# Four-layer image network: capsule routing, spline convolution, attention, circular convolution

A Trainium2 kernel in Tile, and a series of changes to it. Each change is traced through the code, then its result is given.

The kernel runs four layers in turn, each preceded by a statistics pass, and passes activations through the DRAM tiles `x1`, `x2` and `x3`. `layer0` convolves two image rows per tile on TensorE and then runs capsule routing: squash, agreement logits, softmax and a weighted sum, shared among TensorE, VectorE and ScalarE. Its tiles are generators, a new one started every `APART` turns, so that at most two are in flight and the two-slot buffers alternate between them. `layer1` applies a cubic-spline convolution over a ring of three basis strips, `layer2` computes attention per image and channel, and `layer3` applies nine convolution taps with wrapped edges. All semaphores come from the framework's dependency tracking, and each pool tag in SBUF or PSUM has a fixed number of slots.

## The inputs

The reference program's inputs, by name, type and shape:

~~~text
x: float32 [8, 16, 256, 256]
L0_conv_weights: float32 [3, 3, 16, 8, 16]
L1_conv_base_weight: float32 [16, 16, 9, 9]
L1_conv_spline_weight: float32 [16, 16, 9, 9, 8]
L1_conv_spline_scaler: float32 [16, 16, 9, 9]
L1_conv_bias_weight: float32 [16]
L2_conv_Wq: float32 [256, 256]
L2_conv_bq: float32 [256]
L2_conv_Wk: float32 [256, 256]
L2_conv_bk: float32 [256]
L2_conv_Wv: float32 [256, 256]
L2_conv_bv: float32 [256]
L3_conv_weight: float32 [16, 16, 3, 3]
~~~

## The kernel

This version passes the check below.

~~~python
from contextlib import ExitStack
import numpy as np
import concourse.bass as bass
import concourse.tile as tile
from concourse import mybir
from concourse._compat import with_exitstack
F32 = mybir.dt.float32
AF = mybir.ActivationFunctionType
ALU = mybir.AluOpType
AX = mybir.AxisListType
PSUM = bass.MemoryType.PSUM
DRAM = bass.MemoryType.DRAM
B, C, H, W = 8, 16, 256, 256
P = 128
WP = W + 2
GRID_H = 0.4
EPS = 1e-5
APART = 5
_CONST = {}
def _consts():
    p = np.arange(P)
    hi, lo = p // 16, p % 16
    q = np.arange(64)
    sel = np.stack([a * 8 + hi[:, None] == q[None, :] for a in range(8)], 1)
    fold = np.stack([k * 16 + lo[:, None] == q[None, :] for k in range(4)], 1)
    unfold = np.zeros((P, 4, P), np.float32)
    unfold[:64] = fold.transpose(2, 1, 0)
    parts = {
        "ident": np.eye(P),
        "pair": 0.5 * (p[:, None] // 2 == p[None, :] // 2),
        "group": (lo[:, None] // 2 == lo[None, :] // 2) / 16.0,
        "same_lo": lo[:, None] == lo[None, :],
        "ones": np.ones((P, P)),
        "mean": np.full((P, P), 1.0 / P),
        "hi8": hi[:, None] == np.arange(8)[None, :],
        "row0": p[:, None] == np.arange(16)[None, :],
        "fold": fold.reshape(P, 4 * 64),
        "unfold": unfold.reshape(P, 4 * P),
        "sel": sel.reshape(P, 8 * 64),
        "centre": -(hi[:, None] - 3.5),
    }
    at = 0
    cols = []
    for name, a in parts.items():
        a = np.asarray(a, np.float32)
        _CONST[name] = (at, a.shape[1])
        at += a.shape[1]
        cols.append(a)
    return np.ascontiguousarray(np.concatenate(cols, 1))
def _embedding():
    n = 256
    pos = np.arange(C * n, dtype=np.float32)[:, None]
    step = np.float32(-(np.log(10000.0) / n))
    div = np.exp(np.arange(0, n, 2, dtype=np.float32) * step).astype(np.float32)
    ang = (pos * div).astype(np.float32)
    emb = np.zeros((C * n, n), np.float32)
    emb[:, 0::2] = np.sin(ang)
    emb[:, 1::2] = np.cos(ang)
    emb = emb.reshape(C, 2, P, 2, 8, 16)
    return np.ascontiguousarray(emb.transpose(2, 1, 0, 4, 3, 5)).reshape(P, 2, C, n)
def _layout(w0, bw, sw, sc, bias, wq, bq, wk, bk, wv, bv, w3):
    w0 = w0.reshape(3, 3, C, P)
    l0 = np.zeros((4, 2, C, 2, 2, P), np.float32)
    for j in range(2):
        for kh in range(3):
            l0[j + kh, 0, :, j, 0] = w0[kh, 0]
            l0[j + kh, 1, :, j, 0] = w0[kh, 1]
            l0[j + kh, 0, :, j, 1] = w0[kh, 2]
    l0 = l0.reshape(P, 4 * P)
    sw = sw.transpose(4, 1, 2, 3, 0).reshape(P, 81 * C)
    sc = np.broadcast_to(sc.transpose(1, 2, 3, 0).reshape(1, C, 81 * C), (8, C, 81 * C)).reshape(P, 81 * C)
    bt = bw.transpose(1, 2, 3, 0).reshape(C, 9, 3, 3, C)
    main = np.zeros((8, C, 9, 3, 8, C), np.float32)
    halo = np.zeros((2, C, 9, 3, 8, C), np.float32)
    for ro in range(8):
        for dh in range(3):
            ri = ro + dh - 1
            if 0 <= ri < 8:
                main[ri, :, :, :, ro] = bt[:, :, dh]
            else:
                halo[int(ri == 8), :, :, :, ro] = bt[:, :, dh]
    main = main.reshape(P, 9 * 3 * P)
    halo = halo.reshape(32, 9 * 3 * P)
    b1 = np.tile(bias, 8).reshape(P, 1)
    qk = np.concatenate([wq.T, wk.T], 1).reshape(2, P, 512).transpose(1, 0, 2)
    v = wv.T.reshape(2, P, 256).transpose(1, 0, 2)
    bqk = np.broadcast_to(np.concatenate([bq, bk]), (P, 512))
    b2v = bv.reshape(2, P).T
    l3 = np.zeros((B, C, 9, B, C), np.float32)
    for dh in range(3):
        for dw in range(3):
            for b in range(B):
                l3[b, :, dh * 3 + dw, b] = w3[:, :, 2 - dh, 2 - dw].T
    l3 = l3.reshape(P, 9 * P)
    made = dict(l0=l0, sw=sw, sc=sc, main=main, halo=halo, b1=b1, qk=qk, v=v, bqk=bqk, b2v=b2v, l3=l3)
    return {k: np.ascontiguousarray(a, np.float32) for k, a in made.items()}
class _Net:
    def __init__(self, ctx, tc, d, out):
        self.tc, self.nc, self.d, self.out = tc, tc.nc, d, out
        self.const = ctx.enter_context(tc.tile_pool(name="const", bufs=1))
        self.dram = ctx.enter_context(tc.tile_pool(name="scratch", bufs=1, space=DRAM))
        nc = self.nc
        nc.scalar.preload_act_table_set("natural_log_exp_and_others")
        n = d["consts"].shape[1]
        ct = self.const.tile([P, n], F32, name="ct")
        nc.sync.dma_start(out=ct, in_=d["consts"])
        self.k = {name: ct[:, at : at + w] for name, (at, w) in _CONST.items()}
        self.x1 = self.dram.tile([B, 8, C, 32, W], F32, name="x1")
        self.x2 = [self.dram.tile([16, 8, C, 16, 2, 16], F32, name=f"x2_{b}") for b in range(B)]
        self.x3 = self.dram.tile([P, 2, 16, 8, W], F32, name="x3")
    def rstd(self, pool, var, name):
        nc = self.nc
        n = var.shape[1]
        v = pool.tile([P, n], F32, name=f"{name}_v")
        nc.vector.tensor_scalar(v, var, EPS, None, ALU.add)
        r = pool.tile([P, n], F32, name=f"{name}_r")
        nc.scalar.activation(r, v, AF.Ln)
        nc.scalar.activation(r, r, AF.Exp, scale=-0.5)
        t = pool.tile([P, n], F32, name=f"{name}_t")
        nc.vector.tensor_tensor(t, r, r, ALU.mult)
        nc.vector.tensor_tensor(t, t, v, ALU.mult)
        nc.vector.tensor_scalar(t, t, -0.5, 1.5, ALU.mult, ALU.add)
        nc.vector.tensor_tensor(r, r, t, ALU.mult)
        return r
    def combine(self, pool, psum, avg, mean, var, name):
        nc = self.nc
        n = mean.shape[1]
        ps = psum.tile([P, n], F32, name=f"{name}_pm", tag="gn")
        nc.tensor.matmul(ps, avg, mean, start=True, stop=True)
        m = pool.tile([P, n], F32, name=f"{name}_m")
        nc.vector.tensor_copy(m, ps)
        e = pool.tile([P, n], F32, name=f"{name}_e")
        nc.vector.tensor_tensor(e, mean, m, ALU.subtract)
        nc.vector.tensor_tensor(e, e, e, ALU.mult)
        nc.vector.tensor_tensor(e, e, var, ALU.add)
        ps2 = psum.tile([P, n], F32, name=f"{name}_pv", tag="gn")
        nc.tensor.matmul(ps2, avg, e, start=True, stop=True)
        return m, self.rstd(pool, ps2, name)
    def by_channel(self, pool, psum, m, r, name):
        nc = self.nc
        dg = pool.tile([P, 2, 8], F32, name=f"{name}_dg")
        nc.vector.tensor_scalar(dg[:, 0, :], self.k["hi8"], m, None, ALU.mult)
        nc.vector.tensor_scalar(dg[:, 1, :], self.k["hi8"], r, None, ALU.mult)
        ps = psum.tile([P, 2, 8], F32, name=f"{name}_pb", tag="gn")
        nc.tensor.matmul(ps, self.k["same_lo"], dg, start=True, stop=True)
        out = self.const.tile([P, 2, 8], F32, name=f"{name}_bc")
        nc.vector.tensor_copy(out, ps)
        return out
    def stats_bc(self, st, name):
        nc, tc = self.nc, self.tc
        with tc.tile_pool(name=f"{name}_sb", bufs=1) as pool, tc.tile_pool(
            name=f"{name}_ps", bufs=1, space=PSUM
        ) as psum:
            mv = pool.tile([P, 2], F32, name=f"{name}_mv")
            nc.vector.bn_aggr(mv, st.rearrange("p n s -> p (n s)"))
            m, r = self.combine(pool, psum, self.k["pair"], mv[:, 0:1], mv[:, 1:2], name)
            return self.by_channel(pool, psum, m, r, name)
    def stats0(self):
        nc, tc = self.nc, self.tc
        x = self.d["x"].rearrange("b c h w -> (b c) (h w)")
        n, cols = 16, 4096
        with tc.tile_pool(name="s0", bufs=3) as pool, tc.tile_pool(name="s0s", bufs=1) as one:
            st = one.tile([P, n * 8, 6], F32, name="st0")
            for i in range(n):
                t = pool.tile([P, cols], F32, name="xs")
                nc.sync.dma_start(out=t, in_=x[:, i * cols : (i + 1) * cols])
                for j in range(8):
                    nc.vector.bn_stats(st[:, i * 8 + j, :], t[:, j * 512 : (j + 1) * 512])
            return self.stats_bc(st, "g0")
    def squash(self, pool, psum, s, name):
        nc = self.nc
        sq = pool.tile([P, 512], F32, name="sq", tag="q_sq")
        nc.scalar.activation(sq, s, AF.Square)
        n2 = psum.tile([64, P], F32, name="n2", tag="n2", bufs=2)
        fold = self.k["fold"].rearrange("p (k m) -> p k m", k=4)
        for k in range(4):
            nc.tensor.matmul(n2, fold[:, k, :], sq[:, k * P : (k + 1) * P], start=k == 0, stop=k == 3)
        m = pool.tile([64, P], F32, name="m", tag="q_m")
        nc.vector.tensor_scalar(m, n2, 1e-18, None, ALU.max)
        f = pool.tile([64, P], F32, name="f", tag="q_f")
        nc.scalar.activation(f, m, AF.Ln)
        nc.scalar.activation(f, f, AF.Exp, scale=0.5)
        r = pool.tile([64, P], F32, name="r", tag="q_r")
        nc.vector.reciprocal(r, f)
        nc.vector.tensor_tensor(r, r, m, ALU.mult)
        nc.vector.tensor_tensor(f, f, r, ALU.add)
        nc.vector.tensor_scalar(m, m, 2.0, 2.0, ALU.mult, ALU.add)
        nc.vector.reciprocal(m, m)
        nc.vector.tensor_tensor(f, f, m, ALU.mult)
        fb = psum.tile([P, 512], F32, name="fb", tag="n2", bufs=2)
        unfold = self.k["unfold"].rearrange("p (k m) -> p k m", k=4)
        for k in range(4):
            nc.tensor.matmul(fb[:, k * P : (k + 1) * P], unfold[:64, k, :], f, start=True, stop=True)
        p = pool.tile([P, 512], F32, name=name, tag=f"q_{name}")
        nc.vector.tensor_tensor(p, s, fb, ALU.mult)
        return p
    def route(self, pools, v, p, name):
        nc = self.nc
        big, small, psum = pools
        bc = p.unsqueeze(1).to_broadcast([P, 8, 512])
        pr = big.tile([P, 8, 512], F32, name="pr", tag="big")
        nc.vector.tensor_tensor(pr, v, bc, ALU.mult)
        pl = psum.tile([64, 512], F32, name="pl", tag="cv", bufs=3)
        sel = self.k["sel"].rearrange("p (a m) -> p a m", a=8)
        for a in range(8):
            nc.tensor.matmul(pl, sel[:, a, :], pr[:, a, :], start=a == 0, stop=a == 7)
        ls = small.tile([64, 512], F32, name="ls")
        nc.scalar.copy(ls, pl)
        yield
        lg = psum.tile([P, 4, 8, 8], F32, name="lg", tag="lg", bufs=2)
        for k in range(4):
            nc.tensor.transpose(
                lg[:, k].rearrange("p a b -> p (a b)"), ls[:, k * P : (k + 1) * P], self.k["ident"][:64, :64]
            )
        mx = small.tile([P, 4, 8], F32, name="mx")
        nc.vector.tensor_reduce(mx, lg.rearrange("p k a b -> p k b a"), AX.X, ALU.max)
        e = small.tile([P, 4, 8, 8], F32, name="e")
        nc.vector.tensor_tensor(e, lg, mx.unsqueeze(2).to_broadcast([P, 4, 8, 8]), ALU.subtract)
        nc.scalar.activation(e, e, AF.Exp)
        sm = small.tile([P, 4, 8], F32, name="sm")
        nc.vector.tensor_reduce(sm, e.rearrange("p k a b -> p k b a"), AX.X, ALU.add)
        nc.vector.reciprocal(sm, sm)
        nc.vector.tensor_tensor(e, e, sm.unsqueeze(2).to_broadcast([P, 4, 8, 8]), ALU.mult)
        rt = psum.tile([64, 512], F32, name="rt", tag="rt", bufs=1)
        for k in range(4):
            nc.tensor.transpose(
                rt[:, k * P : (k + 1) * P], e[:, k].rearrange("p a b -> p (a b)"), self.k["ident"]
            )
        rs = small.tile([64, 512], F32, name="rs")
        nc.scalar.copy(rs, rt)
        rd = self.dram.tile([8, 8, 512], F32, name="rd", bufs=3)
        nc.sync.dma_start(out=rd.rearrange("a b x -> (a b) x"), in_=rs)
        wv = big.tile([P, 8, 512], F32, name="wv", tag="big")
        for b in range(B):
            nc.sync.dma_start(
                out=wv[b * 16 : b * 16 + 16], in_=rd[:, b, :].unsqueeze(0).to_broadcast([16, 8, 512])
            )
        yield
        nc.vector.tensor_tensor(wv, wv, v, ALU.mult)
        nc.vector.tensor_tensor(wv[:, 0:4], wv[:, 0:4], wv[:, 4:8], ALU.add)
        nc.vector.tensor_tensor(wv[:, 0:2], wv[:, 0:2], wv[:, 2:4], ALU.add)
        s = small.tile([P, 512], F32, name=name)
        nc.vector.tensor_tensor(s, wv[:, 0], wv[:, 1], ALU.add)
        yield
        return s
    def layer0(self, bc, tiles=range(128)):
        nc, tc = self.nc, self.tc
        x = self.d["x"]
        xf = x.rearrange("b c h w -> (b c) (h w)")
        with ExitStack() as st:
            one = st.enter_context(tc.tile_pool(name="l0_one", bufs=1))
            io = st.enter_context(tc.tile_pool(name="l0_io", bufs=2))
            big = st.enter_context(tc.tile_pool(name="l0_big", bufs=3))
            small = st.enter_context(tc.tile_pool(name="l0_small", bufs=2))
            psum = st.enter_context(tc.tile_pool(name="l0_ps", bufs=1, space=PSUM))
            w = one.tile([P, 2, 2, P], F32, name="w0")
            nc.sync.dma_start(out=w.rearrange("p j k m -> p (j k m)"), in_=self.d["l0"])
            stats = self.const.tile([P, 128, 6], F32, name="st1")
            mean = bc[:, 0, :].unsqueeze(2)
            rstd = bc[:, 1, :].unsqueeze(2)
            ring = []
            for i in range(3):
                t = one.tile([P, 8, WP], F32, name=f"raw{i}")
                nc.vector.tensor_copy(t, mean.to_broadcast([P, 8, WP]))
                ring.append(t)
            def load(i):
                h = 2 * i
                raw = ring[i % 3]
                for r in range(4):
                    row = h - 1 + r
                    if not 0 <= row < H:
                        at = slice(r * 32, r * 32 + 32)
                        nc.vector.tensor_copy(raw[at], mean[at].to_broadcast([32, 8, WP]))
                        continue
                    for dx in range(2):
                        at = r * 32 + dx * 16
                        nc.sync.dma_start(
                            out=raw[at : at + 16, :, 1 - dx : 1 - dx + W],
                            in_=x[:, :, row, :].rearrange("a c w -> c a w"),
                        )
                res = io.tile([P, 512], F32, name="res", bufs=4)
                nc.sync.dma_start(out=res, in_=xf[:, h * W : h * W + 512])
                xn = io.tile([P, 8, WP], F32, name="xn")
                nc.gpsimd.tensor_tensor(xn, raw, mean.to_broadcast([P, 8, WP]), ALU.subtract)
                nc.gpsimd.tensor_tensor(xn, xn, rstd.to_broadcast([P, 8, WP]), ALU.mult)
                x4 = io.tile([P, 4, WP], F32, name="x4")
                nc.gpsimd.tensor_tensor(x4, xn[:, 0:4], xn[:, 4:8], ALU.add)
                nc.gpsimd.tensor_tensor(x4[:, 0:2], x4[:, 0:2], x4[:, 2:4], ALU.add)
                nc.gpsimd.tensor_tensor(x4[:, 0], x4[:, 0], x4[:, 1], ALU.add)
                return xn, x4, res
            tiles = list(tiles)
            loaded = {tiles[0]: load(tiles[0])}
            def one_tile(i):
                h = 2 * i
                if i + 1 in tiles:
                    loaded[i + 1] = load(i + 1)
                xn, x4, res = loaded.pop(i)
                v = big.tile([P, 8, 512], F32, name="v", bufs=2)
                for j in range(2):
                    for a in range(0, 8, 2):
                        cv = psum.tile([P, 2, W], F32, name="cv", tag="cv", bufs=3)
                        for k in range(2):
                            nc.tensor.matmul(
                                cv,
                                w[:, j, k, :],
                                xn[:, a : a + 2, 2 * k : 2 * k + W],
                                start=k == 0,
                                stop=k == 1,
                            )
                        nc.scalar.copy(v[:, a : a + 2, j * W : (j + 1) * W], cv)
                    yield
                ms = psum.tile([P, 2, W], F32, name="ms", tag="n2", bufs=2)
                for j in range(2):
                    for k in range(2):
                        nc.tensor.matmul(
                            ms[:, j],
                            w[:, j, k, :],
                            x4[:, 0, 2 * k : 2 * k + W],
                            start=k == 0,
                            stop=k == 1,
                        )
                s1 = small.tile([P, 512], F32, name="s1")
                nc.scalar.activation(s1, ms.rearrange("p j w -> p (j w)"), AF.Copy, scale=0.125)
                pools = (big, small, psum)
                p1 = self.squash(small, psum, s1, "p1")
                yield
                s2 = yield from self.route(pools, v, p1, "s2")
                p2 = self.squash(small, psum, s2, "p2")
                nc.vector.tensor_tensor(p2, p2, p1, ALU.add)
                yield
                s3 = yield from self.route(pools, v, p2, "s3")
                p3 = self.squash(small, psum, s3, "p3")
                y = io.tile([P, 512], F32, name="y")
                nc.vector.tensor_tensor(y, p3, res, ALU.add)
                nc.vector.bn_stats(stats[:, i, :], y)
                for b in range(B):
                    nc.sync.dma_start(
                        out=self.x1[b, h % 8 : h % 8 + 2, :, h // 8, :].rearrange("r c w -> c r w"),
                        in_=y[b * 16 : b * 16 + 16].rearrange("c (r w) -> c r w", r=2),
                    )
            going = []
            todo = list(tiles)
            turn = 0
            while todo or going:
                if todo and turn % APART == 0:
                    going.append(one_tile(todo.pop(0)))
                turn += 1
                going = [g for g in going if next(g, "end") != "end"]
            return stats
    def layer1(self, bc, images=range(B), strips=range(16)):
        nc, tc = self.nc, self.tc
        with ExitStack() as st:
            one = st.enter_context(tc.tile_pool(name="l1_one", bufs=1))
            tw = one.tile([P, 10, 3, 8, C], F32, name="tw")
            wm = one.tile([P, 3, P], F32, name="wm")
            wh = one.tile([32, 3, P], F32, name="wh")
            with tc.tile_pool(name="l1_w", bufs=1) as pool:
                sw = pool.tile([P, 9, 9 * C], F32, name="sw")
                nc.sync.dma_start(out=sw.rearrange("p m f -> p (m f)"), in_=self.d["sw"])
                sc = pool.tile([P, 9, 9 * C], F32, name="sc")
                nc.sync.dma_start(out=sc.rearrange("p m f -> p (m f)"), in_=self.d["sc"])
                main = pool.tile([P, 9, 3 * P], F32, name="main")
                nc.sync.dma_start(out=main.rearrange("p m f -> p (m f)"), in_=self.d["main"])
                halo = pool.tile([32, 9, 3 * P], F32, name="halo")
                nc.sync.dma_start(out=halo.rearrange("p m f -> p (m f)"), in_=self.d["halo"])
                nc.vector.tensor_tensor(sw, sw, sc, ALU.mult)
                ws = pool.tile([P, 3, 3, C], F32, name="ws")
                wf = ws.rearrange("p h w o -> p (h w o)")
                nc.vector.tensor_reduce(wf, sw.rearrange("p m f -> p f m"), AX.X, ALU.add)
                nc.vector.tensor_scalar(wf, wf, 1.0 / 6.0, None, ALU.mult)
                nc.vector.memset(tw, 0.0)
                for dh in range(3):
                    for ro in range(8):
                        nc.vector.tensor_copy(tw[:, ro + dh, :, ro, :], ws[:, dh])
                nc.vector.tensor_reduce(
                    wm.rearrange("p w m -> p (w m)"), main.rearrange("p m f -> p f m"), AX.X, ALU.add
                )
                nc.vector.tensor_reduce(
                    wh.rearrange("p w m -> p (w m)"), halo.rearrange("p m f -> p f m"), AX.X, ALU.add
                )
            io = st.enter_context(tc.tile_pool(name="l1_io", bufs=2))
            mid = st.enter_context(tc.tile_pool(name="l1_mid", bufs=2))
            psum = st.enter_context(tc.tile_pool(name="l1_ps", bufs=3, space=PSUM))
            b1 = one.tile([P, 1], F32, name="b1")
            nc.sync.dma_start(out=b1, in_=self.d["b1"])
            sd = one.tile([P, 8], F32, name="sd")
            nc.vector.tensor_scalar(sd, bc[:, 1, :], 1.0 / GRID_H, None, ALU.mult)
            bd = one.tile([P, 8], F32, name="bd")
            nc.vector.tensor_tensor(bd, bc[:, 0, :], sd, ALU.mult)
            nc.vector.tensor_scalar(bd, bd, -1.0, self.k["centre"], ALU.mult, ALU.add)
            def bases(pool, out, d):
                shape = list(d.shape)
                e2 = pool.tile(shape, F32, name="e2")
                nc.vector.tensor_scalar(e2, d, 2.0, 2.0, ALU.min, ALU.subtract)
                e1 = pool.tile(shape, F32, name="e1")
                nc.vector.tensor_scalar(e1, d, 1.0, 1.0, ALU.min, ALU.subtract)
                q = pool.tile(shape, F32, name="q")
                nc.scalar.activation(q, e2, AF.Square)
                nc.scalar.activation(d, e1, AF.Square, scale=2.0)
                nc.vector.tensor_tensor(q, q, e2, ALU.mult)
                nc.gpsimd.tensor_tensor(d, d, e1, ALU.mult)
                nc.vector.tensor_tensor(out, d, q, ALU.subtract)
            d0 = one.tile([P, 1], F32, name="d0")
            nc.scalar.activation(d0, self.k["centre"], AF.Abs)
            z0 = one.tile([P, 1], F32, name="z0")
            bases(one, z0, d0)
            zrow = one.tile([P, WP], F32, name="zrow")
            nc.vector.tensor_copy(zrow, z0.to_broadcast([P, WP]))
            ring = []
            for i in range(3):
                t = one.tile([P, 8, 2, WP], F32, name=f"bases{i}")
                for col in (0, WP - 1):
                    nc.vector.tensor_copy(
                        t[:, :, :, col : col + 1].rearrange("p r k o -> p (r k) o"),
                        z0.unsqueeze(1).to_broadcast([P, 16, 1]),
                    )
                ring.append(t)
            sring = []
            for i in range(2):
                s = one.tile([P, 2, WP], F32, name=f"silu{i}")
                nc.vector.memset(s, 0.0)
                hs = one.tile([32, 2, WP], F32, name=f"halo{i}")
                nc.vector.memset(hs, 0.0)
                sring.append((s, hs))
            stats = self.const.tile([P, 8, 16, 6], F32, name="st2")
            def silu(out, raw, b, n):
                z = io.tile([n, 2, W], F32, name=f"z{n}")
                nc.vector.tensor_scalar(z, raw, bc[:n, 0, b : b + 1], bc[:n, 1, b : b + 1], ALU.subtract, ALU.mult)
                g = io.tile([n, 2, W], F32, name=f"g{n}")
                nc.scalar.activation(g, z, AF.Sigmoid)
                nc.vector.tensor_tensor(out, z, g, ALU.mult)
            def spline_strip(b, j):
                t = ring[j % 3]
                for half in range(2):
                    rs = slice(half * 4, half * 4 + 4)
                    raw = io.tile([P, 4, 2, W], F32, name="rep")
                    for s in range(8):
                        nc.sync.dma_start(
                            out=raw[s * 16 : s * 16 + 16],
                            in_=self.x1[b, rs, :, 2 * j : 2 * j + 2, :].rearrange("r c k w -> c r k w"),
                        )
                    d = mid.tile([P, 4, 2, W], F32, name="d")
                    nc.scalar.activation(d, raw, AF.Abs, bias=bd[:, b : b + 1], scale=sd[:, b : b + 1])
                    bases(mid, t[:, rs, :, 1 : 1 + W], d)
            def conv_strip(b, j):
                cur = ring[j % 3]
                up = ring[(j - 1) % 3][:, 7, 1, :] if j else zrow
                down = ring[(j + 1) % 3][:, 0, 0, :] if j < 15 else zrow
                res = io.tile([P, 2, W], F32, name="res1")
                nc.sync.dma_start(
                    out=res, in_=self.x1[b, :, :, 2 * j : 2 * j + 2, :].rearrange("r c k w -> (r c) k w")
                )
                hr = io.tile([32, 2, W], F32, name="hr")
                if j in (0, 15):
                    nc.vector.tensor_copy(hr, bc[:32, 0, b : b + 1].unsqueeze(1).to_broadcast([32, 2, W]))
                k0 = int(j == 0)
                nc.sync.dma_start(out=hr[0:16, k0:], in_=self.x1[b, 7, :, 2 * j - 1 + k0 : 2 * j + 1, :])
                k1 = 2 - int(j == 15)
                nc.sync.dma_start(out=hr[16:32, :k1], in_=self.x1[b, 0, :, 2 * j + 1 : 2 * j + 1 + k1, :])
                s, hs = sring[j % 2]
                silu(s[:, :, 1 : 1 + W], res, b, P)
                silu(hs[:, :, 1 : 1 + W], hr, b, 32)
                ps = psum.tile([P, 2, W], F32, name="ps")
                first = True
                for rr in range(8):
                    for dx in range(3):
                        nc.tensor.matmul(
                            ps,
                            tw[:, rr + 1, dx].rearrange("p r o -> p (r o)"),
                            cur[:, rr, :, dx : dx + W],
                            start=first,
                            stop=False,
                        )
                        first = False
                for k, rr, src in ((0, 0, up), (1, 0, cur[:, 7, 0, :]), (0, 9, cur[:, 0, 1, :]), (1, 9, down)):
                    for dx in range(3):
                        nc.tensor.matmul(
                            ps[:, k],
                            tw[:, rr, dx].rearrange("p r o -> p (r o)"),
                            src[:, dx : dx + W],
                            start=False,
                            stop=False,
                        )
                for dx in range(3):
                    nc.tensor.matmul(ps, wh[:, dx, :], hs[:, :, dx : dx + W], start=False, stop=False)
                for dx in range(3):
                    nc.tensor.matmul(ps, wm[:, dx, :], s[:, :, dx : dx + W], start=False, stop=dx == 2)
                y = io.tile([P, 16, 2, 16], F32, name="y1")
                for k in range(2):
                    nc.vector.scalar_tensor_tensor(
                        y[:, :, k, :],
                        ps[:, k].rearrange("p (n j) -> p n j", j=16),
                        b1,
                        res[:, k].rearrange("p (n j) -> p n j", j=16),
                        ALU.add,
                        ALU.add,
                    )
                nc.vector.bn_stats(stats[:, b, j, :], y.rearrange("p n k j -> p (n k j)"))
                nc.sync.dma_start(
                    out=self.x2[b][j].rearrange("r c n k j -> (r c) (n k j)"),
                    in_=y.rearrange("p n k j -> p (n k j)"),
                )
            for b in images:
                spline_strip(b, 0)
                for j in strips:
                    if j < 15:
                        spline_strip(b, j + 1)
                    conv_strip(b, j)
            return stats
    def stats2(self, st):
        nc, tc = self.nc, self.tc
        with tc.tile_pool(name="g2_sb", bufs=1) as pool, tc.tile_pool(name="g2_ps", bufs=1, space=PSUM) as psum:
            mv = pool.tile([P, 2, 8], F32, name="g2_mv")
            for b in range(B):
                nc.vector.bn_aggr(mv[:, :, b], st[:, b].rearrange("p n s -> p (n s)"))
            m, r = self.combine(pool, psum, self.k["group"], mv[:, 0], mv[:, 1], "g2")
            dg = pool.tile([P, 2, 8, 16], F32, name="g2_dg")
            for i, t in enumerate((m, r)):
                nc.vector.tensor_tensor(
                    dg[:, i],
                    self.k["row0"].unsqueeze(1).to_broadcast([P, 8, 16]),
                    t.unsqueeze(2).to_broadcast([P, 8, 16]),
                    ALU.mult,
                )
            ps = psum.tile([P, 256], F32, name="g2_pb", tag="gn")
            nc.tensor.matmul(ps, self.k["ones"], dg.rearrange("p i b c -> p (i b c)"), start=True, stop=True)
            out = self.const.tile([P, 2, 8, 16], F32, name="g2_bc")
            nc.vector.tensor_copy(out.rearrange("p i b c -> p (i b c)"), ps)
            return out
    def layer2(self, bc, images=range(B), channels=range(C)):
        nc, tc = self.nc, self.tc
        with ExitStack() as st:
            one = st.enter_context(tc.tile_pool(name="l2_one", bufs=1))
            load = st.enter_context(tc.tile_pool(name="l2_load", bufs=2))
            mid = st.enter_context(tc.tile_pool(name="l2_mid", bufs=2))
            psum = st.enter_context(tc.tile_pool(name="l2_ps", bufs=2, space=PSUM))
            wqk = one.tile([P, 2, 512], F32, name="wqk")
            nc.sync.dma_start(out=wqk, in_=self.d["qk"])
            wv = one.tile([P, 2, 256], F32, name="wv2")
            nc.sync.dma_start(out=wv, in_=self.d["v"])
            bqk = one.tile([P, 512], F32, name="bqk")
            nc.sync.dma_start(out=bqk, in_=self.d["bqk"])
            bv = one.tile([P, 2], F32, name="bv")
            nc.sync.dma_start(out=bv, in_=self.d["b2v"])
            emb = one.tile([P, 2, C, 256], F32, name="emb")
            nc.sync.dma_start(out=emb, in_=self.d["emb"])
            stats = self.const.tile([P, P, 6], F32, name="st3")
            for b in images:
                x2 = self.x2[b]
                pt = load.tile([P, 2, 8, C, 32], F32, name="pt")
                for hn in range(16):
                    at = hn % 8 * 16
                    nc.sync.dma_start(
                        out=pt[at : at + 16, hn // 8].rearrange("n r c f -> n (r c) f"),
                        in_=x2[hn].rearrange("r c n k j -> n (r c) (k j)"),
                    )
                for c in channels:
                    if c % 8 == 0:
                        res = load.tile([P, 8, 16, 2, 16], F32, name="res2")
                        nc.sync.dma_start(
                            out=res.rearrange("p c n k j -> p (c n k j)"),
                            in_=x2[:, :, c : c + 8].rearrange("h r c n k j -> (h r) (c n k j)"),
                        )
                    self.attend(mid, psum, b, c, pt, res, emb, wqk, wv, bqk, bv, bc, stats)
            return stats
    def attend(self, mid, psum, b, c, pt, res, emb, wqk, wv, bqk, bv, bc, stats):
        nc = self.nc
        t = mid.tile([P, 2, 8, 32], F32, name="t")
        nc.vector.tensor_scalar(
            t, pt[:, :, :, c, :], bc[:, 0, b, c : c + 1], bc[:, 1, b, c : c + 1], ALU.subtract, ALU.mult
        )
        t = t.rearrange("p h r f -> p h (r f)")
        nc.gpsimd.tensor_tensor(t, t, emb[:, :, c, :], ALU.add)
        qk = mid.tile([P, 2, 512], F32, name="qk")
        for k in range(2):
            ps = psum.tile([P, 512], F32, name="pqk")
            for n in range(2):
                nc.tensor.matmul(ps, t[:, n, k * P : (k + 1) * P], wqk[:, n, :], start=n == 0, stop=n == 1)
            nc.vector.tensor_tensor(qk[:, k, :], ps, bqk, ALU.add)
        pv = psum.tile([P, 2, 256], F32, name="pv")
        vt = mid.tile([P, 2, 2, 2, 8, 8], F32, name="vt")
        for k in range(2):
            for n in range(2):
                nc.tensor.matmul(pv[:, k], wv[:, n, k * P : (k + 1) * P], t[:, n, :], start=n == 0, stop=n == 1)
        for k in range(2):
            src = pv[:, k].rearrange("p (r i o s) -> p o i r s", r=8, i=2, o=2)
            for o in range(2):
                nc.scalar.activation(vt[:, k, o], src[:, o], AF.Identity, bias=bv[:, k : k + 1])
        ps = psum.tile([P, 2, 256], F32, name="psc")
        for k in range(2):
            for n in range(2):
                nc.tensor.matmul(
                    ps[:, k],
                    qk[:, n, 256 + k * P : 256 + (k + 1) * P],
                    qk[:, n, 0:256],
                    start=n == 0,
                    stop=n == 1,
                )
        a = mid.tile([P, 2, 256], F32, name="a")
        nc.scalar.activation(a, ps, AF.Sigmoid, scale=1.0 / 16.0)
        po = psum.tile([P, 2, 256], F32, name="po")
        for o in range(2):
            for k in range(2):
                nc.tensor.matmul(
                    po[:, o], vt[:, k, o].rearrange("p i r s -> p (i r s)"), a[:, k, :], start=k == 0, stop=k == 1
                )
        y = mid.tile([P, 2, 16, 16], F32, name="y2", bufs=3)
        nc.vector.tensor_tensor(
            y,
            po.rearrange("p o (n j) -> p o n j", j=16),
            res[:, c % 8].rearrange("p n k j -> p k n j"),
            ALU.add,
        )
        y = y.rearrange("p o n j -> p o (n j)")
        i = b * C + c
        nc.vector.bn_stats(stats[:, i, :], y.rearrange("p o w -> p (o w)"))
        nc.sync.dma_start(out=self.x3[i].rearrange("k h r w -> (h r) k w"), in_=y)
    def stats3(self, st):
        nc, tc = self.nc, self.tc
        with tc.tile_pool(name="g3_sb", bufs=1) as pool, tc.tile_pool(name="g3_ps", bufs=1, space=PSUM) as psum:
            mv = pool.tile([P, 2, P], F32, name="g3_mv")
            for i in range(P):
                nc.vector.bn_aggr(mv[:, :, i], st[:, i])
            pm = psum.tile([P, P], F32, name="g3_pm0", tag="gn")
            nc.tensor.matmul(pm, self.k["mean"], mv[:, 0], start=True, stop=True)
            e = pool.tile([P, P], F32, name="g3_e0")
            nc.vector.tensor_tensor(e, mv[:, 0], pm, ALU.subtract)
            nc.vector.tensor_tensor(e, e, e, ALU.mult)
            nc.vector.tensor_tensor(e, e, mv[:, 1], ALU.add)
            own = pool.tile([P, 2], F32, name="g3_own")
            for i, a in enumerate((mv[:, 0], e)):
                pc = psum.tile([P, 1], F32, name="g3_pc", tag="gn")
                nc.tensor.matmul(pc, a, self.k["mean"][:, 0:1], start=True, stop=True)
                nc.vector.tensor_copy(own[:, i : i + 1], pc)
            m, r = self.combine(pool, psum, self.k["pair"], own[:, 0:1], own[:, 1:2], "g3")
            out = self.const.tile([P, 2], F32, name="g3_out")
            nc.vector.tensor_copy(out[:, 0:1], m)
            nc.vector.tensor_copy(out[:, 1:2], r)
            return out
    def layer3(self, mr, strips=range(16)):
        nc, tc = self.nc, self.tc
        out = self.out.rearrange("b c h w -> (b c) h w")
        with ExitStack() as st:
            one = st.enter_context(tc.tile_pool(name="l3_one", bufs=1))
            io = st.enter_context(tc.tile_pool(name="l3_io", bufs=2))
            psum = st.enter_context(tc.tile_pool(name="l3_ps", bufs=4, space=PSUM))
            w = one.tile([P, 9, P], F32, name="w3")
            nc.sync.dma_start(out=w.rearrange("p t m -> p (t m)"), in_=self.d["l3"])
            for hn in strips:
                xs = io.tile([P, 18, W], F32, name="x3s")
                nc.sync.dma_start(out=xs[:, 0, :], in_=self.x3[:, 1, (hn - 1) % 16, 7, :])
                nc.sync.dma_start(
                    out=xs[:, 1:17, :].rearrange("p (k r) w -> p k (r w)", k=2),
                    in_=self.x3[:, :, hn].rearrange("p k r w -> p k (r w)"),
                )
                nc.sync.dma_start(out=xs[:, 17, :], in_=self.x3[:, 0, (hn + 1) % 16, 0, :])
                xn = io.tile([P, 18, WP], F32, name="x3n")
                nc.vector.tensor_scalar(xn[:, :, 1 : 1 + W], xs, mr[:, 0:1], mr[:, 1:2], ALU.subtract, ALU.mult)
                nc.vector.tensor_copy(xn[:, :, 0:1], xn[:, :, W : W + 1])
                nc.vector.tensor_copy(xn[:, :, WP - 1 : WP], xn[:, :, 1:2])
                y = io.tile([P, 16, W], F32, name="y3")
                for r in range(0, 16, 2):
                    ps = psum.tile([P, 2, W], F32, name="p3s")
                    for tap in range(9):
                        dh, dw = tap // 3, tap % 3
                        nc.tensor.matmul(
                            ps,
                            w[:, tap, :],
                            xn[:, r + dh : r + dh + 2, dw : dw + W],
                            start=tap == 0,
                            stop=tap == 8,
                        )
                    nc.vector.tensor_tensor(y[:, r : r + 2, :], ps, xs[:, r + 1 : r + 3, :], ALU.add)
                nc.sync.dma_start(out=out[:, hn * 16 : hn * 16 + 16, :], in_=y)
@with_exitstack
def net_kernel(ctx: ExitStack, tc: tile.TileContext, d: dict, out: bass.AP):
    net = _Net(ctx, tc, d, out)
    st = net.layer0(net.stats0())
    st = net.layer1(net.stats_bc(st, "g1"))
    st = net.layer2(net.stats2(st))
    net.layer3(net.stats3(st))
def _arrays(
    x,
    L0_conv_weights,
    L1_conv_base_weight,
    L1_conv_spline_weight,
    L1_conv_spline_scaler,
    L1_conv_bias_weight,
    L2_conv_Wq,
    L2_conv_bq,
    L2_conv_Wk,
    L2_conv_bk,
    L2_conv_Wv,
    L2_conv_bv,
    L3_conv_weight,
):
    made = _layout(
        *map(
            np.asarray,
            (
                L0_conv_weights,
                L1_conv_base_weight,
                L1_conv_spline_weight,
                L1_conv_spline_scaler,
                L1_conv_bias_weight,
                L2_conv_Wq,
                L2_conv_bq,
                L2_conv_Wk,
                L2_conv_bk,
                L2_conv_Wv,
                L2_conv_bv,
                L3_conv_weight,
            ),
        )
    )
    return {"x": np.ascontiguousarray(x), "consts": _consts(), "emb": _embedding(), **made}
def kernel(**inputs):
    import concourse.bacc as bacc
    from concourse.bass_utils import run_bass_kernel_spmd
    nc = bacc.Bacc("TRN2", target_bir_lowering=False, num_devices=1)
    arrays, d = {}, {}
    for name, a in _arrays(**inputs).items():
        arrays[f"in_{name}_dram"] = a
        d[name] = nc.dram_tensor(f"in_{name}_dram", a.shape, F32, kind="ExternalInput").ap()
    out = nc.dram_tensor("out_0_dram", (B, C, H, W), F32, kind="ExternalOutput").ap()
    with tile.TileContext(nc) as tc:
        net_kernel(tc, d, out)
    r = run_bass_kernel_spmd(nc, [arrays], core_ids=[0])
    return r.results[0]["out_0_dram"]
~~~

## The check

Each version is built for the chip and then run in the instruction-level simulator with its race detector on. The run must end, and the outputs must be finite and agree with the reference within bounds. A version can fail by a data race (a PSUM bank conflict among them), a semaphore race, a deadlock, NaN or inf, wrong values, a read of memory that it has not written, or a refusal by the build. The simulator fills memory that was never written with NaN and refuses most reads of bytes that still belong to an earlier tile. Tile gives a tile its slot at its first write; tiles of one tag take their slots in the order in which the code first writes them, while other ready work may be reordered; a deadlock over slots is found when the kernel is built.

## Change 1, to the kernel above

~~~diff
--- before.py
+++ after.py
@@ -171,28 +171,16 @@
         nc = self.nc
         sq = pool.tile([P, 512], F32, name="sq", tag="q_sq")
         nc.scalar.activation(sq, s, AF.Square)
-        n2 = psum.tile([64, P], F32, name="n2", tag="n2", bufs=2)
-        fold = self.k["fold"].rearrange("p (k m) -> p k m", k=4)
-        for k in range(4):
-            nc.tensor.matmul(n2, fold[:, k, :], sq[:, k * P : (k + 1) * P], start=k == 0, stop=k == 3)
-        m = pool.tile([64, P], F32, name="m", tag="q_m")
-        nc.vector.tensor_scalar(m, n2, 1e-18, None, ALU.max)
-        f = pool.tile([64, P], F32, name="f", tag="q_f")
-        nc.scalar.activation(f, m, AF.Ln)
-        nc.scalar.activation(f, f, AF.Exp, scale=0.5)
-        r = pool.tile([64, P], F32, name="r", tag="q_r")
-        nc.vector.reciprocal(r, f)
-        nc.vector.tensor_tensor(r, r, m, ALU.mult)
-        nc.vector.tensor_tensor(f, f, r, ALU.add)
-        nc.vector.tensor_scalar(m, m, 2.0, 2.0, ALU.mult, ALU.add)
-        nc.vector.reciprocal(m, m)
-        nc.vector.tensor_tensor(f, f, m, ALU.mult)
-        fb = psum.tile([P, 512], F32, name="fb", tag="n2", bufs=2)
-        unfold = self.k["unfold"].rearrange("p (k m) -> p k m", k=4)
-        for k in range(4):
-            nc.tensor.matmul(fb[:, k * P : (k + 1) * P], unfold[:64, k, :], f, start=True, stop=True)
+        n2 = psum.tile([P, 512], F32, name="n2", tag="n2", bufs=2)
+        nc.tensor.matmul(n2, self.k["same_lo"], sq, start=True, stop=True)
+        nc.vector.tensor_scalar(sq, n2, 1e-18, None, ALU.max)
+        f = pool.tile([P, 512], F32, name="f", tag="q_f")
+        nc.scalar.activation(f, sq, AF.Ln)
+        nc.scalar.activation(sq, sq, AF.Ln, bias=1.0)
+        nc.vector.scalar_tensor_tensor(f, f, 0.5, sq, ALU.mult, ALU.subtract)
+        nc.scalar.activation(f, f, AF.Exp)
         p = pool.tile([P, 512], F32, name=name, tag=f"q_{name}")
-        nc.vector.tensor_tensor(p, s, fb, ALU.mult)
+        nc.vector.tensor_tensor(p, s, f, ALU.mult)
         return p
     def route(self, pools, v, p, name):
         nc = self.nc
~~~

In `squash`, this change replaces the `fold`/`unfold` matmuls and the reciprocal chain with one `same_lo` matmul into a full-width `n2`, then two `Ln`, a combine and an `Exp`. Two things are to be checked: whether `same_lo` and the log form give every partition the factor the old chain gave, and whether each read of `sq` completes before `sq` is overwritten in place.

`same_lo[p, q]` is 1 where `lo` agrees, so the matmul gives `n2[q, x]` the sum of `sq[p, x]` over the eight partitions that share q's `lo`. The `fold` matmuls formed that sum in row `k * 16 + lo`, and `unfold` sent the row to every partition with that `lo`. With m the sum clamped at 1e-18, the old chain yields 2·sqrt(m) / (2m + 2). The new one yields exp(0.5·ln m − ln(m + 1)), which is also sqrt(m) / (1 + m), and both logarithms are finite. Every partition gets the same factor. At 512 fp32 columns `n2` fills one 2 KiB bank, the size of its slot.

`nc.vector.tensor_scalar(sq, n2, 1e-18, None, ALU.max)` reads `n2`, which exists only once the matmul has consumed the squares in `sq`. The first `Ln` reads the clamped `sq` into `f`. The second overwrites `sq` element for element on the same engine, ordered behind that read by a tracked dependency. The combine then reads `f` and `sq`, and `Exp` follows it on `f`. No read of `sq` meets a later value.

Verdict: it passes the check.

Result: the version passed the check.

## Change 2, on top of change 1

~~~diff
--- before.py
+++ after.py
@@ -173,11 +173,14 @@
         nc.scalar.activation(sq, s, AF.Square)
         n2 = psum.tile([P, 512], F32, name="n2", tag="n2", bufs=2)
         nc.tensor.matmul(n2, self.k["same_lo"], sq, start=True, stop=True)
-        nc.vector.tensor_scalar(sq, n2, 1e-18, None, ALU.max)
+        nn = pool.tile([P, 512], F32, name="nn", tag="q_nn")
+        nc.vector.tensor_scalar(nn, n2, 1e-18, None, ALU.max)
+        l1 = pool.tile([P, 512], F32, name="l1", tag="q_l1")
+        nc.scalar.activation(l1, nn, AF.Ln)
+        l2 = pool.tile([P, 512], F32, name="l2", tag="q_l2")
+        nc.scalar.activation(l2, nn, AF.Ln, bias=1.0)
         f = pool.tile([P, 512], F32, name="f", tag="q_f")
-        nc.scalar.activation(f, sq, AF.Ln)
-        nc.scalar.activation(sq, sq, AF.Ln, bias=1.0)
-        nc.vector.scalar_tensor_tensor(f, f, 0.5, sq, ALU.mult, ALU.subtract)
+        nc.vector.scalar_tensor_tensor(f, l1, 0.5, l2, ALU.mult, ALU.subtract)
         nc.scalar.activation(f, f, AF.Exp)
         p = pool.tile([P, 512], F32, name=name, tag=f"q_{name}")
         nc.vector.tensor_tensor(p, s, f, ALU.mult)
~~~

In `squash`, this change gives the clamped norm and the two logarithms tiles of their own, `nn`, `l1` and `l2`, instead of reusing `sq` and `f`. Two things are to be checked: whether `l1` and `l2` both take `nn` unaltered and enter the combine in the right roles, and whether the three added tags fit in SBUF beside everything else live in `layer0`.

`nn` is written once, by the clamp, and both `Ln` activations only read it: `l1` takes ln(m) and `l2`, with `bias=1.0`, takes ln(m + 1). The combine computes 0.5·`l1` − `l2`, and `Exp` makes that sqrt(m) / (1 + m). The roles are right.

For space, the Trainium skill's page "SBUF — State Buffer" leaves 224 − 16 = 208 KiB per partition, 212,992 bytes. `const` stays open throughout: 8292 bytes of `ct`, three statistics tiles of 3072 and 1160 of small results, 18,668 in all. `l0_one` takes 2048 + 3 × 8256 = 26,816. `l0_io` takes 4 × 2048 + 2 × (8256 + 4128 + 2048) = 37,056. `l0_big` takes 5 × 16,384 = 81,920. That leaves at most 48,532.

`l0_small` has two slots per tag. Thirteen tags are 2048 bytes wide: `q_sq`, `q_nn`, `q_l1`, `q_l2`, `q_f`, three `q_p`, `s1`, `s2`, `s3`, `ls` and `rs`. With `mx`, `e` and `sm` adding 1280, the pool needs 2 × 27,904 = 55,808 bytes. It cannot be placed, and the build stops at `l0_small`.

Verdict: the build refuses it.

Result: the version was refused by the build.

~~~text
ValueError: Not enough space for pool "l0_small" with 54.5 kb per partition, max_allocated=0 in MemoryType.SB. There was 47.1875 kb per partition left
  Pool allocated at kernel.py:245
  line 718, in kernel: net_kernel(tc, d, out)
~~~

## Change 3, on top of change 1

~~~diff
--- before.py
+++ after.py
@@ -21,10 +21,9 @@
     p = np.arange(P)
     hi, lo = p // 16, p % 16
     q = np.arange(64)
-    sel = np.stack([a * 8 + hi[:, None] == q[None, :] for a in range(8)], 1)
-    fold = np.stack([k * 16 + lo[:, None] == q[None, :] for k in range(4)], 1)
-    unfold = np.zeros((P, 4, P), np.float32)
-    unfold[:64] = fold.transpose(2, 1, 0)
+    sel = np.zeros((P, 8, P), np.float32)
+    for a in range(8):
+        sel[:64, a] = q[:, None] == a * 8 + hi[None, :]
     parts = {
         "ident": np.eye(P),
         "pair": 0.5 * (p[:, None] // 2 == p[None, :] // 2),
@@ -34,9 +33,7 @@
         "mean": np.full((P, P), 1.0 / P),
         "hi8": hi[:, None] == np.arange(8)[None, :],
         "row0": p[:, None] == np.arange(16)[None, :],
-        "fold": fold.reshape(P, 4 * 64),
-        "unfold": unfold.reshape(P, 4 * P),
-        "sel": sel.reshape(P, 8 * 64),
+        "sel": sel.reshape(P, 8 * P),
         "centre": -(hi[:, None] - 3.5),
     }
     at = 0
@@ -173,11 +170,14 @@
         nc.scalar.activation(sq, s, AF.Square)
         n2 = psum.tile([P, 512], F32, name="n2", tag="n2", bufs=2)
         nc.tensor.matmul(n2, self.k["same_lo"], sq, start=True, stop=True)
-        nc.vector.tensor_scalar(sq, n2, 1e-18, None, ALU.max)
+        nn = pool.tile([P, 512], F32, name="nn", tag="q_nn")
+        nc.vector.tensor_scalar(nn, n2, 1e-18, None, ALU.max)
+        l1 = pool.tile([P, 512], F32, name="l1", tag="q_l1")
+        nc.scalar.activation(l1, nn, AF.Ln)
+        l2 = pool.tile([P, 512], F32, name="l2", tag="q_l2")
+        nc.scalar.activation(l2, nn, AF.Ln, bias=1.0)
         f = pool.tile([P, 512], F32, name="f", tag="q_f")
-        nc.scalar.activation(f, sq, AF.Ln)
-        nc.scalar.activation(sq, sq, AF.Ln, bias=1.0)
-        nc.vector.scalar_tensor_tensor(f, f, 0.5, sq, ALU.mult, ALU.subtract)
+        nc.vector.scalar_tensor_tensor(f, l1, 0.5, l2, ALU.mult, ALU.subtract)
         nc.scalar.activation(f, f, AF.Exp)
         p = pool.tile([P, 512], F32, name=name, tag=f"q_{name}")
         nc.vector.tensor_tensor(p, s, f, ALU.mult)
@@ -188,18 +188,13 @@
         bc = p.unsqueeze(1).to_broadcast([P, 8, 512])
         pr = big.tile([P, 8, 512], F32, name="pr", tag="big")
         nc.vector.tensor_tensor(pr, v, bc, ALU.mult)
-        pl = psum.tile([64, 512], F32, name="pl", tag="cv", bufs=3)
-        sel = self.k["sel"].rearrange("p (a m) -> p a m", a=8)
-        for a in range(8):
-            nc.tensor.matmul(pl, sel[:, a, :], pr[:, a, :], start=a == 0, stop=a == 7)
-        ls = small.tile([64, 512], F32, name="ls")
-        nc.scalar.copy(ls, pl)
-        yield
         lg = psum.tile([P, 4, 8, 8], F32, name="lg", tag="lg", bufs=2)
         for k in range(4):
-            nc.tensor.transpose(
-                lg[:, k].rearrange("p a b -> p (a b)"), ls[:, k * P : (k + 1) * P], self.k["ident"][:64, :64]
-            )
+            for a in range(8):
+                nc.tensor.matmul(
+                    lg[:, k, a, :], pr[:, a, k * P : (k + 1) * P], self.k["hi8"], start=True, stop=True
+                )
+        yield
         mx = small.tile([P, 4, 8], F32, name="mx")
         nc.vector.tensor_reduce(mx, lg.rearrange("p k a b -> p k b a"), AX.X, ALU.max)
         e = small.tile([P, 4, 8, 8], F32, name="e")
@@ -216,16 +211,14 @@
             )
         rs = small.tile([64, 512], F32, name="rs")
         nc.scalar.copy(rs, rt)
-        rd = self.dram.tile([8, 8, 512], F32, name="rd", bufs=3)
-        nc.sync.dma_start(out=rd.rearrange("a b x -> (a b) x"), in_=rs)
+        yield
         wv = big.tile([P, 8, 512], F32, name="wv", tag="big")
-        for b in range(B):
-            nc.sync.dma_start(
-                out=wv[b * 16 : b * 16 + 16], in_=rd[:, b, :].unsqueeze(0).to_broadcast([16, 8, 512])
-            )
-        yield
-        nc.vector.tensor_tensor(wv, wv, v, ALU.mult)
-        nc.vector.tensor_tensor(wv[:, 0:4], wv[:, 0:4], wv[:, 4:8], ALU.add)
+        sel = self.k["sel"].rearrange("p (a m) -> p a m", a=8)
+        for a in range(8):
+            rb = psum.tile([P, 512], F32, name="rb", tag="cv", bufs=3)
+            nc.tensor.matmul(rb, sel[:64, a, :], rs, start=True, stop=True)
+            nc.vector.tensor_tensor(wv[:, a, :], v[:, a, :], rb, ALU.mult)
+        nc.gpsimd.tensor_tensor(wv[:, 0:4], wv[:, 0:4], wv[:, 4:8], ALU.add)
         nc.vector.tensor_tensor(wv[:, 0:2], wv[:, 0:2], wv[:, 2:4], ALU.add)
         s = small.tile([P, 512], F32, name=name)
         nc.vector.tensor_tensor(s, wv[:, 0], wv[:, 1], ALU.add)
@@ -251,7 +244,7 @@
                 t = one.tile([P, 8, WP], F32, name=f"raw{i}")
                 nc.vector.tensor_copy(t, mean.to_broadcast([P, 8, WP]))
                 ring.append(t)
-            def load(i):
+            def one_tile(i):
                 h = 2 * i
                 raw = ring[i % 3]
                 for r in range(4):
@@ -266,7 +259,7 @@
                             out=raw[at : at + 16, :, 1 - dx : 1 - dx + W],
                             in_=x[:, :, row, :].rearrange("a c w -> c a w"),
                         )
-                res = io.tile([P, 512], F32, name="res", bufs=4)
+                res = io.tile([P, 512], F32, name="res")
                 nc.sync.dma_start(out=res, in_=xf[:, h * W : h * W + 512])
                 xn = io.tile([P, 8, WP], F32, name="xn")
                 nc.gpsimd.tensor_tensor(xn, raw, mean.to_broadcast([P, 8, WP]), ALU.subtract)
@@ -275,14 +268,6 @@
                 nc.gpsimd.tensor_tensor(x4, xn[:, 0:4], xn[:, 4:8], ALU.add)
                 nc.gpsimd.tensor_tensor(x4[:, 0:2], x4[:, 0:2], x4[:, 2:4], ALU.add)
                 nc.gpsimd.tensor_tensor(x4[:, 0], x4[:, 0], x4[:, 1], ALU.add)
-                return xn, x4, res
-            tiles = list(tiles)
-            loaded = {tiles[0]: load(tiles[0])}
-            def one_tile(i):
-                h = 2 * i
-                if i + 1 in tiles:
-                    loaded[i + 1] = load(i + 1)
-                xn, x4, res = loaded.pop(i)
                 v = big.tile([P, 8, 512], F32, name="v", bufs=2)
                 for j in range(2):
                     for a in range(0, 8, 2):
@@ -392,7 +377,7 @@
             nc.scalar.activation(d0, self.k["centre"], AF.Abs)
             z0 = one.tile([P, 1], F32, name="z0")
             bases(one, z0, d0)
-            zrow = one.tile([P, WP], F32, name="zrow")
+            zrow = one.tile([P, W + 2], F32, name="zrow")
             nc.vector.tensor_copy(zrow, z0.to_broadcast([P, WP]))
             ring = []
             for i in range(3):
~~~

This change computes `lg` by direct matmuls, spreads `rs` through a reshaped `sel` instead of DRAM, splits `squash` temporaries, and moves loading into `one_tile` with fewer `res` slots. Two things are to be checked: whether the new `sel` carries each row of `rs` to the partitions the `rd` broadcast reached, and whether two `res` slots cover every tile in flight until `y` reads them.

`sel[:64, a]` holds a one at row q, column p where q equals `a * 8 + hi` of p. The matmul with `rs` therefore gives `rb[p, x] = rs[a * 8 + hi, x]`. The DRAM path wrote row `a * 8 + b` to `rd[a, b]` and broadcast `rd[:, b, :]` to partitions `b * 16` to `b * 16 + 15`, whose `hi` is b. Both carry the same rows. Likewise `pr` slices against `hi8` sum over the partitions of each `hi`, as the old `pl` did.

A tile's generator has ten yields, hence eleven segments. Tile i starts at turn 5i and runs its last segment, which reads `res` into `y`, at turn 5i + 10. Tile i + 2 starts in that turn but stands behind tile i in `going`, so its `res` load follows that read in the code. Two slots cover two tiles.

In SBUF, `const` (17,644 bytes), `l0_one` (26,816), `l0_io` (32,960), `l0_big` (81,920) and `l0_small` with twelve 2048-byte tags (51,712) total 211,052 bytes of about 208 KiB. Everything fits.

Verdict: it passes the check.

Result: the version passed the check.

## Change 4, on top of change 3

~~~diff
--- before.py
+++ after.py
@@ -15,7 +15,7 @@
 WP = W + 2
 GRID_H = 0.4
 EPS = 1e-5
-APART = 5
+APART = 6
 _CONST = {}
 def _consts():
     p = np.arange(P)
@@ -97,7 +97,6 @@
         self.const = ctx.enter_context(tc.tile_pool(name="const", bufs=1))
         self.dram = ctx.enter_context(tc.tile_pool(name="scratch", bufs=1, space=DRAM))
         nc = self.nc
-        nc.scalar.preload_act_table_set("natural_log_exp_and_others")
         n = d["consts"].shape[1]
         ct = self.const.tile([P, n], F32, name="ct")
         nc.sync.dma_start(out=ct, in_=d["consts"])
@@ -110,9 +109,10 @@
         n = var.shape[1]
         v = pool.tile([P, n], F32, name=f"{name}_v")
         nc.vector.tensor_scalar(v, var, EPS, None, ALU.add)
+        s = pool.tile([P, n], F32, name=f"{name}_s")
+        nc.scalar.activation(s, v, AF.Sqrt)
         r = pool.tile([P, n], F32, name=f"{name}_r")
-        nc.scalar.activation(r, v, AF.Ln)
-        nc.scalar.activation(r, r, AF.Exp, scale=-0.5)
+        nc.vector.reciprocal(r, s)
         t = pool.tile([P, n], F32, name=f"{name}_t")
         nc.vector.tensor_tensor(t, r, r, ALU.mult)
         nc.vector.tensor_tensor(t, t, v, ALU.mult)
@@ -228,6 +228,7 @@
         nc, tc = self.nc, self.tc
         x = self.d["x"]
         xf = x.rearrange("b c h w -> (b c) (h w)")
+        nc.scalar.preload_act_table_set("natural_log_exp_and_others")
         with ExitStack() as st:
             one = st.enter_context(tc.tile_pool(name="l0_one", bufs=1))
             io = st.enter_context(tc.tile_pool(name="l0_io", bufs=2))
@@ -406,7 +407,7 @@
                 t = ring[j % 3]
                 for half in range(2):
                     rs = slice(half * 4, half * 4 + 4)
-                    raw = io.tile([P, 4, 2, W], F32, name="rep")
+                    raw = io.tile([P, 4, 2, W], F32, name="rep", bufs=3)
                     for s in range(8):
                         nc.sync.dma_start(
                             out=raw[s * 16 : s * 16 + 16],
~~~

This change sets `APART` to 6, computes `rstd` from `Sqrt` and `reciprocal`, moves the activation-table preload into `layer0`, and gives `rep` three slots. Two things are to be checked: whether each activation runs with a table set that holds its function after the preload moves, and whether the third `rep` slot fits in SBUF beside the other tiles of `layer1`.

`rstd` now runs `AF.Sqrt`, once before the preload in `stats0` and again for later layers, and `Sigmoid` runs in `layer1` and `layer2`. The Trainium skill's page "ScalarE: Activation LUTs" says that a back-end pass puts a table load before every activation that needs one. The preload's position therefore does not decide whether each activation runs with a set that holds its function. `reciprocal` and the Newton lines give 1/sqrt(v), with v at least `EPS`. This place holds.

Usable SBUF is about 208 KiB per partition. `const`, open for the whole kernel, holds 7268 bytes of `ct`, three 3072-byte statistics tiles and 1160 of small results: 17,644. `l1_one` holds 18,432 of weights, 49,536 of basis rings, four 2064-byte tiles, `zrow` at 1032 and 88 of scalars: 77,344. `l1_io` has seven 2048-byte tags in two slots, 28,672, and `rep` at 3 × 8192 = 24,576: 53,248.

These leave at most 64,756 bytes. `l1_mid` has `d`, `e2`, `e1` and `q` at 8192 bytes in two slots each, 65,536. It does not fit, and the build stops at that pool.

Verdict: the build refuses it.

Result: the version was refused by the build.

~~~text
ValueError: Not enough space for pool "l1_mid" with 64 kb per partition, max_allocated=0 in MemoryType.SB. There was 62.78125 kb per partition left
  Pool allocated at kernel.py:356
  line 701, in kernel: net_kernel(tc, d, out)
~~~

## Change 5, to the kernel above

~~~diff
--- before.py
+++ after.py
@@ -228,16 +228,14 @@
             )
         rs = small.tile([64, 512], F32, name="rs")
         nc.scalar.copy(rs, rt)
-        rd = self.dram.tile([8, 8, 512], F32, name="rd", bufs=3)
-        nc.sync.dma_start(out=rd.rearrange("a b x -> (a b) x"), in_=rs)
+        yield
         wv = big.tile([P, 8, 512], F32, name="wv", tag="big")
-        for b in range(B):
-            nc.sync.dma_start(
-                out=wv[b * 16 : b * 16 + 16], in_=rd[:, b, :].unsqueeze(0).to_broadcast([16, 8, 512])
-            )
-        yield
-        nc.vector.tensor_tensor(wv, wv, v, ALU.mult)
-        nc.vector.tensor_tensor(wv[:, 0:4], wv[:, 0:4], wv[:, 4:8], ALU.add)
+        sel = self.k["sel"].rearrange("p (a m) -> p a m", a=8)
+        for a in range(8):
+            rb = psum.tile([P, 512], F32, name="rb", tag="cv", bufs=3)
+            nc.tensor.matmul(rb, sel[:64, a, :], rs, start=True, stop=True)
+            nc.vector.tensor_tensor(wv[:, a, :], v[:, a, :], rb, ALU.mult)
+        nc.gpsimd.tensor_tensor(wv[:, 0:4], wv[:, 0:4], wv[:, 4:8], ALU.add)
         nc.vector.tensor_tensor(wv[:, 0:2], wv[:, 0:2], wv[:, 2:4], ALU.add)
         s = small.tile([P, 512], F32, name=name)
         nc.vector.tensor_tensor(s, wv[:, 0], wv[:, 1], ALU.add)
~~~

In `route`, this change replaces the DRAM round trip through `rd` with matmuls of `sel[:64, a, :]` and `rs` into `rb`, multiplied into `wv`, and moves one addition to GpSimd. Two things are to be checked: whether `sel` as `_consts` builds it spreads `rs` over all 128 partitions of `rb`, and whether `rb` and `cv` can share the three `cv` slots.

`_consts` stacks `sel` over a as `[P, 8, 64]` and stores it as 8 × 64 = 512 columns. In `route`, `rearrange("p (a m) -> p a m", a=8)` gives m = 64, so `sel[:64, a, :]` is 64 rows by 64 columns. A matmul's output has one partition per column of its stationary operand. Here that is 64, while `rb` is `psum.tile([P, 512], F32, name="rb", tag="cv", bufs=3)`, with 128.

The contents are a second fault. Row q of this `sel` has its one at column `a * 8 + q // 16`, so it would add rows of `rs` in sixteens instead of sending row `a * 8 + b` to the partitions of b. That would appear only in values, whereas shapes are tested when the instruction is created.

For the slots, `cv` and `rb` are one bank each. Each `cv` is read by the `nc.scalar.copy` after its matmuls and each `rb` by the next multiply, so three slots serve both. The build never gets that far: in the first tile's first `route`, with a = 0, `nc.tensor.matmul(rb, sel[:64, a, :], rs, start=True, stop=True)` is refused.

Verdict: the build refuses it.

Result: the version was refused by the build.

~~~text
AssertionError: matmul output partition dimension mismatch: expected 64 (lhsT free dimension), but got 128
  line 676, in net_kernel: st = net.layer0(net.stats0())
  line 346, in layer0: going = [g for g in going if next(g, "end") != "end"]
  line 325, in one_tile: s2 = yield from self.route(pools, v, p1, "s2")
  line 236, in route: nc.tensor.matmul(rb, sel[:64, a, :], rs, start=True, stop=True)
~~~
